# A change to a kernel

A Trainium2 kernel in raw Bass. Each change is traced through the code before it is run; then its result is given, and at the end why.

## The inputs

The reference program's inputs, by name, type and shape:

~~~text
x: float32 [6250, 32]
src: int32 [200000]
dst: int32 [200000]
edge_attr_3: float32 [200000, 3]
edge_attr_32: float32 [200000, 32]
L0_gnn_W: float32 [512, 32]
L0_gnn_b: float32 [32]
L1_gnn_w: float32 [4, 32, 32]
L1_gnn_fc_w: float32 [1, 64]
L1_gnn_fc_b: float32 [1]
L1_gnn_bias: float32 [32]
L2_gnn_W1a: float32 [32, 128]
L2_gnn_b1a: float32 [128]
L2_gnn_W2a: float32 [128, 32]
L2_gnn_b2a: float32 [32]
L2_gnn_W1b: float32 [32, 128]
L2_gnn_b1b: float32 [128]
L2_gnn_W2b: float32 [128, 32]
L2_gnn_b2b: float32 [32]
L3_gnn_lin0_w: float32 [32, 32]
L3_gnn_lin0_b: float32 [32]
L3_gnn_en1_w: float32 [128, 32]
L3_gnn_en1_b: float32 [128]
L3_gnn_en2_w: float32 [1024, 128]
L3_gnn_en2_b: float32 [1024]
L3_gnn_conv_bias: float32 [32]
L3_gnn_gru_wih: float32 [96, 32]
L3_gnn_gru_whh: float32 [96, 32]
L3_gnn_gru_bih: float32 [96]
L3_gnn_gru_bhh: float32 [96]
~~~

## The kernel

This version passes the check below. Parts that the changes do not touch are left out, as marked.

~~~python
import concourse.bass as bass
from concourse import mybir
from contextlib import ExitStack
F32 = mybir.dt.float32
I32 = mybir.dt.int32
I16 = mybir.dt.int16
ALU = mybir.AluOpType
ACT = mybir.ActivationFunctionType
AXX = mybir.AxisListType.X
P = 128
D = 32
ROW = 40
W_SRC, W_DST, W_SLO, W_DLO, W_A3, W_A32 = 0, 1, 2, 3, 4, 7
NY = 16
HEADS = 4
EH = 128
STEPS = 6
U = 4
Q = 4
JOIN = 4
SUB = 32
NEAR = 4
EROW = 136
E_ONE, E_SRC, E_DST, E_TO = EH, EH + 1, EH + 2, EH + 6
TAIL = EROW - EH
# ... lines 26 to 29 left out
    def __init__(self, engine, sem, base=0):
        self.engine, self.sem, self.base, self.n = engine, sem, base, 0
# ... lines 32 to 63 left out
def each_turn(engine, first, end, turn, join=JOIN):
# ... lines 65 to 79 left out
def spread(vector, parts=P):
    return vector.rearrange("(a f) -> a f", a=1).to_broadcast([parts, vector.shape[0]])
# ... lines 82 to 85 left out
        last = k.nc.tensor.matmul(flat[:, b * 512:(b + 1) * 512], k.zeros[:, 0:P], k.zeros[:, :],
                                  start=True, stop=True)
    last.then_inc(done, 1)
def layernorm_relu(k, step, x, h, big, small, squares_summed, scaled):
# ... lines 90 to 93 left out
    step(v.tensor_tensor(h[:, :, :], x[:, :, :], small[:, 0, :].unsqueeze(2).to_broadcast(wide), ALU.subtract))
# ... lines 95 to 99 left out
    step(v.tensor_tensor(h[:, :, :], h[:, :, :], small[:, 1, :].unsqueeze(2).to_broadcast(wide), ALU.mult))
# ... lines 101 to 104 left out
def load_and_prepare(k, a):
    nc = k.nc
    with ExitStack() as ctx:
        sb = lambda n, s, d=F32: ctx.enter_context(nc.sbuf_tensor(n, s, d))
        sem = semaphores(k, ctx)
        en1_rows = sb("en1_rows", [EH, D])
        en2_rows = sb("en2_rows", [P, D * D // P, EH])
        gru_rows = sb("gru_rows", [3 * D, 2, D])
        lin_rows = sb("lin_rows", [D, D])
        w0_rows = sb("w0_rows", [D, NY, D])
# ... lines 115 to 123 left out
        pad_made, turned, steps = sem("pad_made"), sem("turned"), sem("prep_steps")
# ... lines 125 to 128 left out
        def _(sp):
# ... lines 130 to 138 left out
            load(gru_b[:, 0, :], spread(a["L3_gnn_gru_bih"]))
            load(gru_b[:, 1, :], spread(a["L3_gnn_gru_bhh"]))
            load(fc[:, :], a["L1_gnn_fc_w"].to_broadcast([D, 2 * D]))
            load(w1_rows[:, :, :], a["L1_gnn_w"].rearrange("h f o -> f h o"))
            load(k.b0[:, :], spread(a["L0_gnn_b"]))
            load(k.w1[:, :], a["L1_gnn_w"].rearrange("h f o -> (h f) o"))
            load(k.fcb[:, :], spread(a["L1_gnn_fc_b"]))
            load(k.b1[:, :], spread(a["L1_gnn_bias"]))
            for n, s in enumerate("ab"):
# ... lines 148 to 150 left out
                load(k.b2out[:, n, :], spread(a[f"L2_gnn_b2{s}"]))
            load(k.lin_b[:, :], spread(a["L3_gnn_lin0_b"]))
# ... lines 153 to 184 left out
        def _(pe):
# ... lines 186 to 190 left out
            flip(tp[0:D, 2, 0:EH], en1_rows[:, :], k.ident[:, :])
            for s in range(2):
                flip(tp[0:D, 2, P + s * 96:P + s * 96 + 96], gru_rows[:, s, :], k.ident[0:96, 0:96])
            flip(tp[0:D, 3, 0:D], lin_rows[:, :], k.ident[0:D, 0:D]).then_inc(turned, 1)
        @block.vector
        def _(dve):
# ... lines 197 to 201 left out
            step(v.tensor_copy(k.w0[:, :].rearrange("i (o j) -> i j o", j=NY), w0_rows[:, :, :]))
            for s in range(2):
                step(v.tensor_tensor(w1_fc[:, :, :], w1_rows[:, :, :],
                                     fc[:, s * D:s * D + D].unsqueeze(1).to_broadcast([D, HEADS, D]), ALU.mult))
# ... lines 206 to 209 left out
            dve.wait_ge(turned, 1)
            for c in range(8):
                step(v.tensor_copy(k.w2[:, c * P:(c + 1) * P], tp[:, c // 4, c % 4 * P:c % 4 * P + P]))
            step(v.tensor_copy(k.en1[0:D, :], tp[0:D, 2, 0:EH]))
# ... lines 214 to 225 left out
    tiles, last, start = sb("tiles", [P, k.NB]), sb("last", [P, k.NB]), sb("start", [P, k.NB])
# ... lines 227 to 232 left out
def place_key(k, dve, step, s, tiles, counted, summed, numbered, table):
    v = k.nc.vector
    T1 = k.TC + 1
    part, rank, low, scanned, count, tiles_i, tile, last, start, tile_no, ended, of_tile, of_tile_i, mask, sums = tiles
# ... lines 237 to 253 left out
    with dve.Fori(0, k.NB) as b:
        turn = step.turn(b, 4)
        turn(v.tensor_scalar(mask[:, 0:T1], k.hi[:, s, :], k.iota[:, bass.ds(b, 1)], None, ALU.is_equal))
        turn(v.tensor_tensor_scan(scanned[:, :], k.ones[:, 0:1].to_broadcast([P, T1]), mask[:, 0:T1],
                                  start[:, bass.ds(b, 1)], ALU.mult, ALU.add))
        turn(v.tensor_tensor(mask[:, 0:T1], scanned[:, :], mask[:, 0:T1], ALU.mult))
        turn(v.tensor_tensor(rank[:, :], rank[:, :], mask[:, 0:T1], ALU.add))
    step.skip(4 * k.NB)
    wide = [P, k.BC, k.NB]
    step(v.tensor_tensor(ended[:, :, :], last[:, :].unsqueeze(1).to_broadcast(wide),
                         tile_no[:, :].unsqueeze(2).to_broadcast(wide), ALU.is_le))
    step(v.tensor_reduce(of_tile[:, :], ended[:, :, :], AXX, ALU.add))
    step(v.tensor_scalar(of_tile[:, :], of_tile[:, :], float(k.NB - 1), None, ALU.min))
    step(v.tensor_copy(of_tile_i[:, :], of_tile[:, :]))
    dve.sem_inc(table, 1)
    step(v.tensor_copy(part[:, :], rank[:, :]))
    step(v.tensor_scalar(k.keys[:, :], part[:, :], P - 1, None, ALU.bitwise_and))
    step(v.tensor_scalar(part[:, :], part[:, :], 7, None, ALU.logical_shift_right))
    step(v.tensor_copy(low[:, :], k.keys[:, :]))
    step(v.tensor_copy(rank[:, :], part[:, :]))
    step(v.scalar_tensor_tensor(low[:, :], low[:, :], float(k.NT), rank[:, :], ALU.mult, ALU.add))
    step(v.tensor_copy(k.place[:, s, :], low[:, :]))
def store_blocks(k, sp, s, of_tile_i, table, tabled):
    nc = k.nc
    sp.wait_ge(table, 1)
    with nc.allow_non_contiguous_dma(reason="a small table is turned"):
        sp.dma_start(k.block_dram[s].rearrange("(c p) -> p c", p=P), of_tile_i[:, :]).then_inc(tabled, 16)
    sp.wait_ge(tabled, 16)
    sp.dma_start(k.tile_block[0:1, s, U:U + k.BC * P], k.block_dram[s:s + 1, :]).then_inc(tabled, 16)
    sp.wait_ge(tabled, 32)
def count_up(k, pe, count, sums, counted, summed):
    pe.wait_ge(counted, 1)
    k.nc.tensor.matmul(sums[:, 0:k.NB], k.ones[:, :], count[:, :], start=True, stop=True)
    k.nc.tensor.matmul(sums[:, P:P + k.NB], k.below[:, :], count[:, :], start=True, stop=True).then_inc(summed, 1)
def number_tiles(k, pool, tile_no, numbered):
    k.nc.gpsimd.iota(tile_no[:, :], [[P, k.BC]], base=0, channel_multiplier=1,
                     allow_small_or_imprecise_dtypes=True).then_inc(numbered, 1)
def place_edges(k, a):
    nc, s = k.nc, 1
    T1 = k.TC + 1
    with ExitStack() as ctx:
        sb = lambda n, sh, d=F32: ctx.enter_context(nc.sbuf_tensor(f"p1_{n}", sh, d))
        sem = semaphores(k, ctx, "p1_")
        keys = sb("keys", [P, 2, T1], I32)
        tiles = place_tiles(k, sb, nc, ctx, s)
        part, count, tile_no, of_tile_i, sums = tiles[0], tiles[4], tiles[9], tiles[12], tiles[14]
        loaded, cleared, counted, summed = sem("keys_in"), sem("keys_cleared"), sem("counted"), sem("summed")
        steps, numbered, table, tabled = sem("place_steps"), sem("numbered"), sem("table"), sem("tabled")
        block = ctx.enter_context(nc.Block())
        @block.sync
        def _(sp):
            sp.wait_ge(cleared, 1)
            for h, name in enumerate(("src", "dst")):
                sp.dma_start(keys[:, h, 0:k.TC], a[name][0:k.TC * P].rearrange("(p t) -> p t", p=P)).then_inc(loaded, 16)
                sp.dma_start(keys[0:k.REM, h, k.TC:T1], column(a[name][k.TC * P:k.E])).then_inc(loaded, 16)
            store_blocks(k, sp, s, of_tile_i, table, tabled)
        @block.gpsimd
        def _(pool):
            number_tiles(k, pool, tile_no, numbered)
        @block.tensor
        def _(pe):
            count_up(k, pe, count, sums, counted, summed)
        @block.vector
        def _(dve):
            v = nc.vector
            step = Steps(dve, steps)
            step(v.memset(k.tile_block[0:1, :, 0:U], 0))
            v.memset(keys[:, :, k.TC:T1], k.NB * P).then_inc(cleared, 1)
            dve.wait_ge(loaded, 64)
            for h in (1, 0):
                step(v.tensor_scalar(part[:, :], keys[:, h, :], 7, None, ALU.logical_shift_right))
                step(v.tensor_copy(k.hi[:, h, :], part[:, :]))
                step(v.tensor_copy(k.words[:, :, h], keys[:, h, :]))
                step(v.tensor_scalar(part[:, :], keys[:, h, :], P - 1, None, ALU.bitwise_and))
                step(v.tensor_copy(k.words[:, :, 2 + h], part[:, :]))
# ... lines 329 to 335 stand in the diff
        sb = lambda n, sh, d=F32: ctx.enter_context(nc.sbuf_tensor(f"s{s}_{n}", sh, d))
        sem = semaphores(k, ctx, f"s{s}_")
        attr3 = sb("attr3", [P, k.TC + 1, 3])
        rows = [sb(f"rows{h}", [P, C, ROW]) for h in range(2)]
        to = [sb(f"to{h}", [P, C], I32) for h in range(2)]
        loaded = sem("attr3_in")
        attr_in = [sem(f"attr32_in{h}") for h in range(2)]
        packed, free, cleared = sem("packed"), sem("rows_free"), sem("rows_cleared")
        sent = k.sent
        started = sem("scatter_started")
        EACH = C * 16
        base = [0, 0] if s else [EACH * turns + 16, EACH * turns]
        if s:
            tiles = place_tiles(k, sb, nc, ctx, 0)
            count, tile_no, of_tile_i, sums = tiles[4], tiles[9], tiles[12], tiles[14]
            counted, summed = sem("counted"), sem("summed")
            steps, numbered, table, tabled = sem("place_steps"), sem("numbered"), sem("table"), sem("tabled")
        block = ctx.enter_context(nc.Block())
        main = a["edge_attr_32"][0:k.TC * P, :].rearrange("(p t) f -> p t f", p=P)
        @block.sync
        def _(sp):
            sp.dma_start(attr3[:, 0:k.TC, :], a["edge_attr_3"][0:k.TC * P, :].rearrange("(p t) f -> p t f", p=P)).then_inc(loaded, 16)
            sp.dma_start(attr3[0:k.REM, k.TC, :], a["edge_attr_3"][k.TC * P:k.E, :]).then_inc(loaded, 16)
            sp.wait_ge(cleared, 2)
            with sp.Fori(0, turns) as i:
                for h in range(2):
                    sp.wait_ge(free, 2 * i + h + 1)
                    sp.dma_start(rows[h][:, :, W_A32:W_A32 + D],
                                 main[:, bass.ds(i * (2 * C) + h * C, C), :]).then_inc(attr_in[h], 16)
            sp.wait_ge(free, 2 * turns + 1)
            sp.dma_start(rows[0][0:k.REM, 0, W_A32:W_A32 + D], a["edge_attr_32"][k.TC * P:k.E, :]).then_inc(attr_in[0], 16)
            if s:
                store_blocks(k, sp, 0, of_tile_i, table, tabled)
        @block.tensor
        def _(pe):
            if s:
                count_up(k, pe, count, sums, counted, summed)
        @block.vector
        def _(dve):
            v = nc.vector
            for h in range(2):
                v.memset(rows[h][:, :, :], 0.0).then_inc(cleared, 1)
            if s:
                place_key(k, dve, Steps(dve, steps), 0, tiles, counted, summed, numbered, table)
        @block.gpsimd
        def _(pool):
            g = nc.gpsimd
            def scatter(h, n, parts=P):
                for u in range(n):
                    g.indirect_dma_start(k.edges[s], bass.IndirectOffsetOnAxis(ap=to[h][0:parts, u:u + 1], axis=0),
                                         rows[h][0:parts, u, :], None).then_inc(sent[h], 16)
            if s:
                number_tiles(k, pool, tile_no, numbered)
            pool.wait_ge(k.padded, 2 * Q * Q * 16)
            with pool.Fori(0, turns) as i:
                for h in range(2):
                    pool.wait_ge(packed, 2 * i + h + 1)
                    pool.wait_ge(attr_in[h], 16 * i + 16)
                    pool.sem_inc(started, 1)
                    scatter(h, C)
            pool.wait_ge(packed, 2 * turns + 1)
            pool.wait_ge(attr_in[0], 16 * turns + 16)
            scatter(0, 1, k.REM)
            pool.wait_ge(sent[0], base[0] + EACH * turns + 16)
            pool.wait_ge(sent[1], base[1] + EACH * turns)
        @block.scalar
        def _(act):
            a_ = nc.scalar
            def pack(h, at, n, parts=P):
                a_.activation(rows[h][0:parts, 0:n, 0:4], k.words[0:parts, at, :], ACT.Copy)
                a_.activation(rows[h][0:parts, 0:n, W_A3:W_A3 + 3], attr3[0:parts, at, :], ACT.Copy)
                a_.activation(to[h][0:parts, 0:n], k.place[0:parts, s, at], ACT.Copy).then_inc(packed, 1)
            def turn(i, opening=False):
                for h in range(2):
                    if not opening:
                        act.wait_ge(sent[h], EACH * i + base[h])
                        act.sem_inc(free, 1)
                    pack(h, bass.ds(i * (2 * C) + h * C, C), C)
# ... lines 414 to 422 left out
def read_sorted(k):
    nc = k.nc
    C = k.NT // Q // Q
    with ExitStack() as ctx:
        sb = lambda n, s, d=F32: ctx.enter_context(nc.sbuf_tensor(n, s, d))
        sem = semaphores(k, ctx)
        rows = [[sb(f"sorted{s}{h}", [P, C, ROW]) for h in range(2)] for s in range(2)]
        vec = sb("vec", [P, C, 3])
        sq = sb("vec_sq", [P, C, 3])
        cross = sb("vec_cross", [P, C, 3])
        t = sb("harm_t", [P, C, 6])
        harm = [sb(f"harm{h}", [P, C, NY]) for h in range(2)]
# ... lines 435 to 437 left out
        n = k.NT // C
# ... lines 439 to 442 left out
        def _(sp):
            with sp.Fori(0, n // 2) as i:
                for h in range(2):
                    sp.wait_ge(used, 2 * i + h + 1)
                    for s in range(2):
                        sp.dma_start(rows[s][h][:, :, :], view[s][:, bass.ds((2 * i + h) * C, C), :]).then_inc(rows_in[h], 16)
        @block.scalar
        def _(act):
            with act.Fori(0, n // 2) as i:
                for h in range(2):
# ... lines 453 to 455 left out
                    act.dma_start(k.harm_dram.rearrange("p (t j) -> p t j", j=NY)[:, bass.ds((2 * i + h) * C, C), :],
                                  harm[h][:, :, :]).then_inc(stored, 16)
                    act.wait_ge(stored, (2 * i + h + 3) * 16)
        @block.vector
        def _(dve):
# ... lines 461 to 465 left out
            with dve.Fori(0, n // 2) as i:
                for h in range(2):
                    c = 2 * i + h
                    step = Steps(dve, steps, c * K)
                    at = bass.ds(c * C, C)
# ... lines 471 to 483 left out
                    step(v.tensor_tensor(vec[:, :, :], raw, t[:, :, 0].unsqueeze(2).to_broadcast([P, C, 3]), ALU.mult))
# ... lines 485 to 498 left out
                    o = lambda j: harm[h][:, :, j]
# ... lines 500 to 517 left out
def refine_edges(k):
    nc, s = k.nc, 1
    NT, NW, NB = k.NT, k.NW, k.NB
# ... lines 521 to 526 left out
    with ExitStack() as ctx:
# ... lines 528 to 535 left out
        before = sb("before", [P, P])
# ... lines 537 to 558 left out
        def _(sp):
            sp.dma_start(blk_i[:, :], k.block_dram[s:s + 1, :].to_broadcast([P, k.BC * P])).then_inc(loaded, 16)
            with nc.allow_non_contiguous_dma(reason="a small table is turned"):
# ... lines 562 to 566 left out
            for n, what in enumerate((starts, firsts)):
                sp.dma_start(what[:, :], k.start_dram[n:n + 1, :].to_broadcast([P, NW])).then_inc(loaded, 16)
            sp.wait_ge(listed, 1)
            with nc.allow_non_contiguous_dma(reason="small tables are turned"):
# ... lines 571 to 623 left out
        def _(dve):
# ... lines 625 to 641 left out
            step(v.tensor_tensor(in_block[:, :, :], blk_of[:, :].unsqueeze(2).to_broadcast(wide),
                                 k.iota[:, 0:NB].unsqueeze(1).to_broadcast(wide), ALU.is_equal))
# ... lines 644 to 667 left out
            step(v.scalar_tensor_tensor(start[0:NB, :], tiles_of[0:NB, 0:1].to_broadcast([NB, KINDS]), float(P), start[0:NB, :], ALU.mult, ALU.add))
# ... lines 669 to 675 left out
            for n in range(KINDS):
# ... lines 677 to 679 left out
                v.tensor_copy(wide_start[n % 2][0:NB, :], start[0:NB, n:n + 1].to_broadcast([NB, P])).then_inc(spread_out, 1)
# ... lines 681 to 694 left out
            for n in range(PIECES):
# ... lines 696 to 700 left out
                v.tensor_copy(whole[:, :, E_SRC - EH], k.other[s][:, at]).then_inc(tail_made, 1)
                v.tensor_copy(whole[:, :, E_TO - EH], place[:, at]).then_inc(tail_made, 1)
                v.tensor_tensor(rows[:, :, E_DST - EH:E_DST - EH + NEAR], ends[:, at].unsqueeze(2).to_broadcast(wide),
                                k.iota[:, 0:NEAR].unsqueeze(1).to_broadcast(wide), ALU.subtract).then_inc(tail_made, 1)
# ... lines 705 to 721 left out
            step(v.tensor_tensor(nodes[:, :, :], node[:, :].unsqueeze(2).to_broadcast(wide), k.iota[:, 0:NEAR].unsqueeze(1).to_broadcast(wide), ALU.add))
# ... lines 723 to 732 left out
def project_nodes(k, name, src, rhs, width, sinks, sink, finish=None, store=None):
    nc, G = k.nc, k.G
    with ExitStack() as ctx:
        sb = lambda n, s, d=F32: ctx.enter_context(nc.sbuf_tensor(f"{name}_{n}", s, d))
        pb = lambda n, s: ctx.enter_context(nc.psum_tensor(f"{name}_{n}", s, F32))
        sem = semaphores(k, ctx, f"{name}_")
        group, flat = sb("group", [P, G, D]), sb("flat", [D, G * P])
        turned_ps, product = pb("turned_ps", [D, 1024]), pb("product", [P, 512])
        copied, turned, flattened = sem("copied"), sem("turned"), sem("flattened")
        multiplied, sunk, steps, stored = sem("multiplied"), sem("sunk"), sem("steps"), sem("stored")
        block = ctx.enter_context(nc.Block())
        @block.gpsimd
        def _(pool):
            with pool.Fori(0, k.NG) as g:
                pool.wait_ge(turned, g + 1)
                nc.gpsimd.tensor_copy(group[:, :, :], src[:, bass.ds(g * G, G), :]).then_inc(copied, 1)
        @block.tensor
        def _(pe):
            pe.sem_inc(turned, 1)
            with pe.Fori(0, k.NG) as g:
# ... lines 753 to 755 left out
                last.then_inc(turned, 1)
# ... lines 757 to 761 left out
                last.then_inc(multiplied, 1)
        @block.scalar
        def _(act):
            act.sem_inc(multiplied, 1)
            with act.Fori(0, k.NG) as g:
                act.wait_ge(turned, g + 2)
                act.wait_ge(multiplied, g + 1)
                nc.scalar.activation(flat[:, :], turned_ps[:, 0:G * P], ACT.Copy).then_inc(flattened, 1)
        @block.vector
        def _(dve):
# ... lines 772 to 774 left out
            with dve.Fori(0, k.NG) as g:
                dve.wait_ge(multiplied, g + 2)
# ... lines 777 to 791 left out
def harmonic_table(k):
    nc, G = k.nc, k.G
    with ExitStack() as ctx:
        sb = lambda n, s, d=F32: ctx.enter_context(nc.sbuf_tensor(n, s, d))
        sem = semaphores(k, ctx)
        group, flat, wide = sb("t0_group", [P, G, D]), sb("t0_flat", [D, G * P]), sb("t0_wide", [P, 2, G, NY * D])
        turned_ps = ctx.enter_context(nc.psum_tensor("t0_turned", [D, 1024], F32))
        product = ctx.enter_context(nc.psum_tensor("t0_product", [P, 6, 512], F32))
        copied, turned, flattened = sem("t0_copied"), sem("t0_turned_s"), sem("t0_flattened")
        multiplied, taken, stored = sem("t0_multiplied"), sem("t0_taken"), sem("t0_stored")
# ... lines 802 to 804 left out
        def _(pool):
            with pool.Fori(0, k.NG) as g:
                pool.wait_ge(turned, g + 1)
                nc.gpsimd.tensor_copy(group[:, :, :], k.H[:, bass.ds(g * G, G), :]).then_inc(copied, 1)
        @block.tensor
        def _(pe):
            pe.sem_inc(turned, 1)
            pe.sem_inc(taken, 6)
            with pe.Fori(0, k.NG) as g:
# ... lines 814 to 816 left out
                last.then_inc(turned, 1)
                pe.wait_ge(flattened, g + 1)
                for j in range(G):
                    pe.wait_ge(taken, g * G + j + (6 if j == 0 else 1))
                    nc.tensor.matmul(product[:, j % 6, :], flat[:, j * P:(j + 1) * P], k.w0[:, :],
                                     start=True, stop=True).then_inc(multiplied, 1)
        @block.scalar
        def _(act):
            with act.Fori(0, k.NG) as g:
                act.wait_ge(turned, g + 2)
                act.wait_ge(taken, g * G + 6)
                nc.scalar.activation(flat[:, :], turned_ps[:, 0:G * P], ACT.Copy).then_inc(flattened, 1)
        @block.vector
        def _(dve):
            dve.sem_inc(stored, 16)
            for g in range(k.NG):
                if g >= 1:
                    dve.wait_ge(stored, g * 16)
                for j in range(G):
                    dve.wait_ge(multiplied, g * G + j + 1)
                    nc.vector.tensor_copy(wide[:, g % 2, j, :], product[:, j % 6, :]).then_inc(taken, 1)
        @block.sync
        def _(sp):
            for g in range(k.NG):
                sp.wait_ge(taken, 6 + (g + 1) * G)
                sp.dma_start(out[:, g * G:(g + 1) * G, :], wide[:, g % 2, :, :]).then_inc(stored, 16)
                sp.wait_ge(stored, 16 * (g + 2))
def gather_all(k, pool, s, free, copied, passed, started, index, table, into, landed, base, before=0, written=None):
    g = k.nc.gpsimd
    fills = before // (k.TURNS * Q) * (2 * k.TURNS + 1)
    def fill(h, t):
        pool.sem_inc(passed, 1)
        g.tensor_copy(index[h][:, :], k.other[s][:, bass.ds(t, 2 * U)]).then_inc(copied, 1)
    def turn(i, opening=False):
        for q in range(Q):
            pool.wait_ge(free, i * Q + (q + before + 1))
            if written:
                pool.sem_inc(passed, 1)
                pool.wait_ge(written[q], 16 * i + 16)
            pool.wait_ge(copied, i * 2 + (fills + q // 2 + 1))
            pool.sem_inc(started, 1)
            for u in range(U):
                at = q % 2 * U + u
                g.indirect_dma_start(into[q][:, u, :], None, table,
                                     bass.IndirectOffsetOnAxis(ap=index[q // 2][:, at:at + 1], axis=0)).then_inc(landed[q], 16)
            if q == 0:
                if base or not opening:
                    for other in (2, 3):
                        pool.wait_ge(landed[other], i * (16 * U) + base)
                fill(1, i * (Q * U) + 2 * U)
            if q == 2:
                for other in (0, 1):
                    pool.wait_ge(landed[other], i * (16 * U) + (base + 16 * U))
                fill(0, i * (Q * U) + Q * U)
    if base:
        for q in range(2):
            pool.wait_ge(landed[q], base)
    fill(0, 0)
    turn(0, opening=True)
    each_turn(pool, 1, k.TURNS, turn)
    pool.wait_ge(copied, fills + (2 * k.TURNS + 1))
def one_hot_away(k, s, c, hot, near):
    for u in range(U):
        last = k.nc.scalar.activation(hot[:, u, :], k.iota[:, :], ACT.Abs, bias=k.neglo[s][:, bass.ds(c * U + u, 1)])
    last.then_inc(near, 1)
def one_hot_of(k, hot):
    return k.nc.scalar.activation(hot[:, :, :], hot[:, :, :], ACT.Relu, bias=1.0, scale=-1.0)
def blocks_of(k, engine, s, c):
    _, at = k.nc.values_load_multi_w_load_instructions(
        k.tile_block[0:1, s, bass.ds(c * U + U, U)], engines=(engine.engine,), min_val=0, max_val=k.NB - 1,
        skip_runtime_bounds_check_because="the block of a tile is its node's number divided by 128, and NB blocks hold all nodes")
    return at
def harmonic_layer(k):
    nc, s = k.nc, 1
    with ExitStack() as ctx:
        sb = lambda n, sh, d=F32: ctx.enter_context(nc.sbuf_tensor(n, sh, d))
        pb = lambda n, sh: ctx.enter_context(nc.psum_tensor(n, sh, F32))
        sem = semaphores(k, ctx)
        index = [sb(f"h_index{h}", [P, 2 * U], I32) for h in range(2)]
        got = [sb(f"h_got{q}", [P, U, NY * D]) for q in range(Q)]
        harm = [sb(f"h_harm{q}", [P, U, NY]) for q in range(Q)]
        attr = [sb(f"h_attr{q}", [P, U, D]) for q in range(Q)]
        hot = [sb(f"h_hot{q}", [P, U, P]) for q in range(Q)]
        msg = [sb(f"h_msg{q}", [P, U, D]) for q in range(Q)]
        hidden = [sb(f"h_hidden{q}", [P, U * EH]) for q in range(Q)]
        turned = [sb(f"h_turned{q}", [D + 1, U * P]) for q in range(2)]
        product = [sb(f"h_product{h}", [P, U, NY * D]) for h in range(2)]
        big, small = sb("ln_big1", [P, k.NB, D]), sb("ln_small1", [P, 2, k.NB])
        sums = pb("h_sums", [P, 2048])
        turned_ps = pb("h_turned_ps", [D, U * P])
        harm_ps = pb("h_harm_ps", [P, 512])
        hidden_ps = [pb(f"h_hidden_ps{h}", [P, U * P]) for h in range(2)]
        free, copied, passed, started = (sem(f"h_{n}") for n in ("free", "copied", "passed", "started"))
        landed, base = k.landed, k.landed_base
        loaded = [sem(f"h_loaded{q}") for q in range(Q)]
        stored = [sem(f"h_stored{q}") for q in range(Q)]
        near, made, flipped, flat = sem("h_near"), sem("h_made"), sem("h_flipped"), sem("h_flat")
        hidden_done, hidden_made, multiplied, msg_made = sem("h_hid_done"), sem("h_hid_made"), sem("h_multiplied"), sem("h_msg_made")
        spread, ones_set = sem("h_spread"), sem("h_ones_set")
        steps, squares_summed, scaled = sem("h_steps"), sem("squares_summed1"), sem("scaled1")
        rows = k.edges[s].rearrange("(p t) w -> p t w", p=P)
        block = ctx.enter_context(nc.Block())
        @block.sync
        def _(sp):
            def turn(i):
                for q in range(Q):
                    c = i * Q + q
                    sp.wait_ge(free, c + 1)
                    sp.dma_start(harm[q][:, :, :], k.harm_dram.rearrange("p (t j) -> p t j", j=NY)[:, bass.ds(c * U, U), :]).then_inc(loaded[q], 16)
                    sp.dma_start(attr[q][:, :, :], rows[:, bass.ds(c * U, U), W_A32:W_A32 + D]).then_inc(loaded[q], 16)
            each_turn(sp, 0, k.TURNS, turn)
        @block.gpsimd
        def _(pool):
            gather_all(k, pool, s, multiplied, copied, passed, started, index, k.harm_table, got, landed, base)
        @block.scalar
        def _(act):
            for q in range(Q):
                act.sem_inc(stored[q], 16)
            act.sem_inc(flat, 1)
            def turn(i):
                for q in range(Q):
# ... lines 938 to 946 stand in the diff
                    one_hot_of(k, hot[q]).then_inc(made, 1)
                    act.wait_ge(hidden_done, c + 1)
                    act.wait_ge(stored[q], 16 * i + 16)
                    nc.scalar.activation(hidden[q][:, :], hidden_ps[q % 2][:, :], ACT.Relu).then_inc(hidden_made, 1)
                    act.wait_ge(hidden_made, c + 1)
                    act.dma_start(k.hid_dram[:, bass.ds(c * (U * EH), U * EH)], hidden[q][:, :]).then_inc(stored[q], 16)
            each_turn(act, 0, k.TURNS, turn)
            for q in range(Q):
                act.wait_ge(stored[q], 16 * (k.TURNS + 1))
            layernorm_root(k, act, small, squares_summed, scaled)
        @block.tensor
        def _(pe):
            pe.sem_inc(free, Q)
            zero_psum(k, sums, 4, steps)
            def flip(i, q):
                pe.wait_ge(loaded[q], 32 * i + 32)
                pe.wait_ge(flat, i * Q + (q + 1))
                for u in range(U):
                    last = nc.tensor.transpose(turned_ps[:, u * P:(u + 1) * P], attr[q][:, u, :], k.ident[:, :])
                last.then_inc(flipped, 1)
            def hide(i, q):
                pe.wait_ge(flat, i * Q + (q + 2))
                for u in range(U):
                    last = nc.tensor.matmul(hidden_ps[q % 2][:, u * EH:(u + 1) * EH], turned[q % 2][:, u * P:(u + 1) * P],
                                            k.en1[:, :], start=True, stop=True)
                last.then_inc(hidden_done, 1)
            def sum_up(i, q):
                c = i * Q + q
                at = blocks_of(k, pe, s, c)
                pe.wait_ge(made, c + 1)
                pe.wait_ge(msg_made, c + 3)
                for u in range(U):
                    last = nc.tensor.matmul(sums[:, bass.ds(at[u] * D, D)], hot[q][:, u, :], msg[q][:, u, :],
                                            start=False, stop=True, skip_group_check=True)
                last.then_inc(free, 1)
            def turn(i, opening=False):
                for q in range(Q):
                    flip(i, q)
                    if q >= 1:
                        sum_up(i, q - 1)
                    elif not opening:
                        sum_up(i - 1, Q - 1)
                    hide(i, q)
            pe.wait_ge(ones_set, 2)
            turn(0, opening=True)
            each_turn(pe, 1, k.TURNS, turn)
            sum_up(k.TURNS - 1, Q - 1)
        @block.vector
        def _(dve):
            v = nc.vector
            for h in range(2):
                v.memset(turned[h][D:D + 1, :], 1.0).then_inc(ones_set, 1)
            dve.sem_inc(msg_made, 2)
            dve.sem_inc(multiplied, Q)
            def turn(i):
                for q in range(Q):
                    c = i * Q + q
                    dve.wait_ge(msg_made, c + 1)
                    dve.wait_ge(landed[q], i * (16 * U) + (base + 16 * U))
                    dve.wait_ge(spread, c + 1)
# ... lines 1007 to 1013 stand in the diff
                    v.tensor_reduce(msg[q][:, :, :].rearrange("p u o -> p (u o)"),
                                    product[q % 2][:, :, :].rearrange("p u (o j) -> p (u o) j", j=NY), AXX, ALU.add).then_inc(msg_made, 1)
            each_turn(dve, 0, k.TURNS, turn)
            dve.wait_ge(free, k.TURNS * Q + Q)
            step = Steps(dve, steps, 1)
            step(v.tensor_tensor(k.X[:, :, :], k.X[:, :, :], sums[:, 0:k.NB * D].rearrange("p (b f) -> p b f", f=D), ALU.add))
            step(v.tensor_tensor(k.X[:, :, :], k.X[:, :, :], k.b0[:, :].unsqueeze(1).to_broadcast([P, k.NB, D]), ALU.add))
            layernorm_relu(k, step, k.X, k.H, big, small, squares_summed, scaled)
    k.landed_base += 1 * k.TURNS * 16 * U
def attention_tables(k):
    nc = k.nc
    with ExitStack() as ctx:
        sb = lambda n, s, d=F32: ctx.enter_context(nc.sbuf_tensor(n, s, d))
        sem = semaphores(k, ctx)
        least = sb("at_least", [P, 2])
        table = sb("at_table", [P, k.NB, D + HEADS])
        moved = sb("at_moved", [P, k.NB, HEADS])
        row = sb("at_row", [1, 2])
        ps = ctx.enter_context(nc.psum_tensor("at_ps", [P, 512], F32))
        steps, ready, turned, reduced, spread_s, stored = (sem(f"at_{n}") for n in ("steps", "ready", "turned", "reduced", "spread", "stored"))
        half = k.scores[:, :, HEADS:2 * HEADS]
        block = ctx.enter_context(nc.Block())
        @block.vector
        def _(dve):
            v = nc.vector
            step = Steps(dve, steps)
            step(v.tensor_copy(table[:, :, 0:D], k.H[:, :, :]))
            step(v.tensor_copy(table[:, :, D:D + HEADS], half))
            step(v.tensor_copy(moved[:, :, :], half))
            v.tensor_reduce(least[:, 0:1], moved[:, :, :].rearrange("p b h -> p (b h)"), AXX, ALU.min).then_inc(ready, 1)
            dve.wait_ge(turned, 1)
            v.tensor_reduce(row[:, 0:1], ps[0:1, 0:P], AXX, ALU.min).then_inc(reduced, 1)
            dve.wait_ge(spread_s, 1)
            step(v.tensor_scalar(k.least[:, 0:1], ps[:, 256:257], -1.0, 1.0, ALU.mult, ALU.add))
            step(v.memset(k.most[:, :, :], 0.0))
            dve.sem_inc(ready, 1)
        @block.tensor
        def _(pe):
            pe.wait_ge(ready, 1)
            nc.tensor.transpose(ps[0:1, 0:P], least[:, 0:1], k.ident[:, :]).then_inc(turned, 1)
            pe.wait_ge(reduced, 1)
            nc.tensor.matmul(ps[:, 256:257], k.ones[0:1, :], row[0:1, 0:1], start=True, stop=True).then_inc(spread_s, 1)
        @block.sync
        def _(sp):
            sp.wait_ge(ready, 2)
            sp.dma_start(rows_of(k.near_table), table[:, :, :]).then_inc(stored, 16)
            sp.wait_ge(stored, 16)
def attention_maxima(k):
    nc, s = k.nc, 0
    HALF, PAIRS, F = U // 2, 2, D + HEADS
    with ExitStack() as ctx:
        sb = lambda n, sh, d=F32: ctx.enter_context(nc.sbuf_tensor(n, sh, d))
        pb = lambda n, sh: ctx.enter_context(nc.psum_tensor(n, sh, F32))
        sem = semaphores(k, ctx)
        index = [sb(f"m_index{h}", [P, 2 * U], I32) for h in range(2)]
        got = [sb(f"m_got{q}", [P, U, F]) for q in range(Q)]
        hot = [sb(f"m_hot{q}", [P, U, P]) for q in range(Q)]
        diag = [sb(f"m_diag{h}", [P, HALF, HEADS, P]) for h in range(4)]
        moved = sb("m_moved", [P, 2, U, HEADS])
        best = [sb(f"m_best{h}", [P, U * HEADS]) for h in range(2)]
        spread_ps = [pb(f"m_spread{h}", [P, HALF, HEADS * P]) for h in range(2)]
        ident_ps = pb("m_ident", [P, 512])
        copied, passed, started, ident_made = (sem(f"m_{n}") for n in ("copied", "passed", "started", "ident_made"))
        landed, base = k.landed, k.landed_base
        stored = [sem(f"m_stored{q}") for q in range(Q)]
        near, made, shifted, diag_made, spread_s, taken, kept = (sem(f"m_{n}") for n in ("near", "made", "shifted", "diag_made", "spread", "taken", "kept"))
        block = ctx.enter_context(nc.Block())
        @block.sync
        def _(sp):
            def turn(i):
                for q in range(Q):
                    c = i * Q + q
                    sp.wait_ge(landed[q], i * (16 * U) + (base + 16 * U))
                    sp.dma_start(k.near_rows[:, bass.ds(c * (U * F), U * F)],
# ... lines 1088 to 1097 left out
        def _(act):
            nc.scalar.activation(ident_ps[:, 0:P], k.ident[:, :], ACT.Copy).then_inc(ident_made, 1)
# ... lines 1100 to 1123 left out
        def _(dve):
# ... lines 1125 to 1128 left out
            def spread(i, q, h):
                dve.wait_ge(shifted, i * Q + (Q + q + 1))
                v.tensor_tensor(diag[q % 2 * PAIRS + h][:, :, :, :].rearrange("p u h e -> p (u h) e"),
                                ident_ps[:, 0:P].unsqueeze(1).to_broadcast(wide),
                                moved[:, q % 2, h * HALF:(h + 1) * HALF, :].rearrange("p u h -> p (u h)").unsqueeze(2).to_broadcast(wide),
# ... lines 1134 to 1147 left out
            def turn(i, first=False):
                for q in range(Q):
# ... lines 1150 to 1153 left out
                    for h in range(PAIRS):
                        if some:
                            take(*before, h)
                        spread(i, q, h)
# ... lines 1158 to 1184 left out
def attention_layer(k):
# ... lines 1186 to 1188 left out
    with ExitStack() as ctx:
        sb = lambda n, sh, d=F32: ctx.enter_context(nc.sbuf_tensor(n, sh, d))
        pb = lambda n, sh: ctx.enter_context(nc.psum_tensor(n, sh, F32))
# ... lines 1192 to 1198 left out
        turned_ps = [pb(f"a_turned_ps{h}", [P, U * P]) for h in range(2)]
        own_ps = [pb(f"a_own_ps{h}", [P, 512]) for h in range(2)]
        sums = [pb(f"a_sums{h}", [P, U, 256]) for h in range(2)]
# ... lines 1202 to 1205 left out
        near, made, turned, flat, owned, steps, summed = (
            sem(f"a_{n}") for n in ("near", "made", "turned", "flat", "owned", "steps", "summed"))
# ... lines 1208 to 1213 left out
        def _(sp):
            def turn(i, opening=False):
                for q in range(Q):
# ... lines 1217 to 1222 left out
                    sp.dma_start(inner[q][:, :, 0:EH], k.hid_dram[:, bass.ds(c * (U * EH), U * EH)].rearrange("p (u f) -> p u f", u=U)
                                 ).then_inc(inner_in[q], 16)
                    sp.dma_start(inner[q][:, :, EH:EROW], k.tail_dram[:, bass.ds(c * (U * TAIL), U * TAIL)].rearrange("p (u f) -> p u f", u=U)
# ... lines 1226 to 1243 left out
        def _(act):
# ... lines 1245 to 1251 left out
            def flatten(i, q):
                c = i * Q + q
                act.wait_ge(turned, c + 1)
                a_.activation(cold[q % 2][:, :, :].rearrange("p u e -> p (u e)"), turned_ps[q % 2][:, :], ACT.Copy).then_inc(flat, 1)
# ... lines 1256 to 1273 left out
        def _(pe):
            t_ = nc.tensor
            def turn_over(i, q):
# ... lines 1277 to 1281 left out
                last.then_inc(turned, 1)
# ... lines 1283 to 1312 left out
        def _(dve):
# ... lines 1314 to 1327 left out
            def weigh(i, q):
# ... lines 1329 to 1331 left out
                for u in range(U):
                    wide = [P, HEADS, D]
                    last = v.tensor_tensor(p[:, u, 0:HEADS * D].rearrange("p (h f) -> p h f", h=HEADS),
                                           f[:, u, 0:D].unsqueeze(1).to_broadcast(wide),
                                           p[:, u, HEADS * D:W].unsqueeze(2).to_broadcast(wide), ALU.mult)
# ... lines 1337 to 1366 left out
def attention_output(k):
    nc, G = k.nc, k.G
    with ExitStack() as ctx:
# ... lines 1370 to 1376 left out
        ready, turned, flattened, multiplied, steps = (sem(f"o_{n}") for n in ("ready", "turned_s", "flattened", "multiplied", "steps"))
# ... lines 1378 to 1381 left out
        def _(dve):
# ... lines 1383 to 1386 left out
            with dve.Fori(0, k.NG) as g:
                turn = step.turn(g, K)
                for j in range(G):
                    wide = [P, HEADS, D]
                    turn(v.tensor_tensor(group[:, j, :].rearrange("p (h f) -> p h f", h=HEADS),
                                         k.pooled[:, bass.ds(g * G + j, 1), 0:HEADS * D].rearrange("p a (h f) -> p (a h) f", h=HEADS),
                                         share[:, bass.ds(g * G + j, 1), :].rearrange("p a h -> p (a h)").unsqueeze(2).to_broadcast(wide), ALU.mult))
                dve.sem_inc(ready, 1)
                dve.wait_ge(multiplied, g + 1)
                x = k.X[:, bass.ds(g * G, G), :]
                turn(v.tensor_tensor(x, x, product[:, 0:G * D].rearrange("p (j f) -> p j f", f=D), ALU.add))
                turn(v.tensor_tensor(x, x, k.b1[:, :].unsqueeze(1).to_broadcast([P, G, D]), ALU.add))
# ... lines 1399 to 1402 left out
        def _(pe):
            with pe.Fori(0, k.NG) as g:
# ... lines 1405 to 1407 left out
                last.then_inc(turned, 1)
# ... lines 1409 to 1411 left out
                last.then_inc(multiplied, 1)
        @block.scalar
        def _(act):
            with act.Fori(0, k.NG) as g:
                act.wait_ge(turned, g + 1)
                nc.scalar.activation(flat[:, :], turned_ps[:, 0:G * P], ACT.Copy).then_inc(flattened, 1)
            layernorm_root(k, act, small, squares_summed, scaled)
def node_networks(k):
    nc, G = k.nc, k.G
    half = G * P // 2
    with ExitStack() as ctx:
# ... lines 1423 to 1430 left out
        copied, turned, flattened, first_done, first_made, second_done, steps, stored = (
# ... lines 1432 to 1434 left out
        def _(pool):
            with pool.Fori(0, k.NG) as g:
                pool.wait_ge(turned, g + 1)
                nc.gpsimd.tensor_copy(group[:, :, :], k.H[:, bass.ds(g * G, G), :]).then_inc(copied, 1)
        @block.tensor
        def _(pe):
            pe.sem_inc(turned, 1)
            pe.sem_inc(steps, 2)
            with pe.Fori(0, k.NG) as g:
# ... lines 1444 to 1446 left out
                last.then_inc(turned, 1)
# ... lines 1448 to 1461 left out
        def _(act):
            with act.Fori(0, k.NG) as g:
                act.wait_ge(turned, g + 2)
                nc.scalar.activation(flat[:, :], turned_ps[:, 0:G * P], ACT.Copy).then_inc(flattened, 1)
                act.wait_ge(first_done, g + 1)
                for n in range(2):
                    last = nc.scalar.activation(inner[:, n, :].rearrange("p (m e) -> p m e", m=2), inner_ps[:, n, :, 0:half],
                                                ACT.Relu, bias=k.b2in[:, n:n + 1])
                last.then_inc(first_made, 1)
        @block.vector
        def _(dve):
            with dve.Fori(0, k.NG) as g:
                dve.wait_ge(second_done, g + 1)
                for n, to in enumerate((k.first, second)):
                    nc.vector.tensor_tensor(to[:, bass.ds(g * G, G), :], outer_ps[:, n, 0:G * D].rearrange("p (j f) -> p j f", f=D),
                                            k.b2out[:, n, :].unsqueeze(1).to_broadcast([P, G, D]), ALU.add).then_inc(steps, 1)
# ... lines 1478 to 1482 left out
def gating_layer(k):
    nc, W = k.nc, 2 * D
    with ExitStack() as ctx:
        sb = lambda n, sh, d=F32: ctx.enter_context(nc.sbuf_tensor(n, sh, d))
        pb = lambda n, sh: ctx.enter_context(nc.psum_tensor(n, sh, F32))
# ... lines 1488 to 1496 left out
        sums = [pb(f"g_sums{h}", [P, 512]) for h in range(2)]
# ... lines 1498 to 1600 left out
def edge_conditioned_layer(k, out):
# ... lines 1602 to 1604 left out
    FULL = EH + 1
    PER = P // NEAR
# ... lines 1607 to 1611 left out
    with ExitStack() as ctx:
# ... lines 1613 to 1620 left out
        spread = [sb(f"e_spread{b}", [P, U, NEAR * D]) for b in range(4)]
        outer = [sb(f"e_outer{h}", [P, PER, FULL]) for h in range(2)]
        turned = [sb(f"e_turned{h}", [P, D, PER * NEAR]) for h in range(2)]
# ... lines 1624 to 1644 left out
        r_turned, r_flat, r_done, r_squashed, r_fresh, r_tanh, r_next, r_steps = (
            sem(f"er_{n}") for n in ("turned", "flat", "done", "squashed", "fresh", "tanh", "next", "steps"))
# ... lines 1647 to 1659 left out
        def _(sp):
            n = k.NI
            with nc.allow_non_contiguous_dma(reason="small tables"):
# ... lines 1663 to 1666 left out
                sp.dma_start(base_i[:, :], each_base.to_broadcast([P, IG])).then_inc(tables_in, 16)
                sp.dma_start(free[:, :], k.free_dram[0:chunks].rearrange("(a n) -> a n", a=1)).then_inc(tables_in, 16)
                sp.dma_start(nodes[:, :], k.node_dram[0:n].rearrange("(a n) -> a n", a=1).to_broadcast([P, n])).then_inc(tables_in, 16)
# ... lines 1670 to 1719 left out
        def _(act):
# ... lines 1721 to 1723 left out
            def take_outer(r, t, n):
# ... lines 1725 to 1730 left out
                a_.activation(outer[h][:, at:at + U, :],
                              outer_ps[:, n % 2 * 1024:(n % 2 + 1) * 1024].rearrange("p (x f) -> p x f", x=U)[:, :, 0:FULL],
                              ACT.Copy).then_inc(outer_out, 1)
            def take_turned(r, t, n):
# ... lines 1735 to 1739 left out
                a_.activation(turned[h][:, :, at:at + U * NEAR],
                              turn_ps[:, n % 2 * 512:(n % 2 + 1) * 512].rearrange("p (x i) -> p i x", i=D),
                              ACT.Copy).then_inc(turned_out, 1)
            def take_msg(r, t, h):
# ... lines 1744 to 1746 left out
                a_.activation(msg[h][:, :], msg_ps, ACT.Copy).then_inc(msg_out, 1)
# ... lines 1748 to 1760 left out
            with act.Fori(0, STEPS) as r:
# ... lines 1762 to 1766 left out
                def flatten(g):
                    a_.activation(flat[g % 2][0:D, :], total[:, g * G * P:(g + 1) * G * P], ACT.Relu, bias=k.conv_b[:, 0:1])
                    act.wait_ge(r_turned, r * k.NG + (g + 1))
                    a_.activation(flat[g % 2][D:W, :], turned_ps[g % 2][0:D, :], ACT.Copy).then_inc(r_flat, 1)
# ... lines 1771 to 1799 left out
        def _(pe):
            t_ = nc.tensor
            def multiply(r, t, n, at):
# ... lines 1803 to 1805 left out
                for x in range(U):
                    to = n % 2 * 1024 + x * 256
                    last = t_.matmul(outer_ps[:, to:to + FULL], spread[n % 4][:, x, :],
# ... lines 1809 to 1818 left out
            def sum_up(r, t, h, piece):
# ... lines 1820 to 1823 left out
                for i in range(D * piece // PIECES, D * (piece + 1) // PIECES):
                    t_.matmul(msg_ps, turned[h][:, i, :], k.w2[:, i * D:(i + 1) * D], start=i == 0, stop=False)
# ... lines 1826 to 1886 left out
        def _(dve):
            v = nc.vector
            def expand(r, t, n, at):
# ... lines 1890 to 1892 left out
                for x in range(U):
                    item = t * (2 * PER) + (n * U + x)
                    ends = ring[:, bass.ds(at[x], 1), E_DST:E_DST + NEAR].rearrange("p a f -> p (a f)")
                    last = v.scalar_tensor_tensor(
                        spread[n % 4][:, x, :].rearrange("p (j i) -> p j i", j=NEAR),
                        ends.unsqueeze(2).to_broadcast(wide), nodes[:, bass.ds(item, 1)],
                        got[:, bass.ds(at[x], 1), :].to_broadcast(wide), ALU.is_equal, ALU.mult)
# ... lines 1900 to 1904 left out
            def part_plain(r, t, h):
# ... lines 1906 to 1909 left out
                v.tensor_tensor(plain[h][:, :, :], outer[h][:, :, EH].unsqueeze(2).to_broadcast(wide),
                                k.of_near[:, :].unsqueeze(1).to_broadcast(wide), ALU.mult).then_inc(plain_made, 1)
# ... lines 1912 to 1977 left out
def build(nc, a, out):
# ... lines 1979 to 1982 left out
    k.harm_dram = dram("harmonics", [P, k.NT * NY])
    k.block_dram = dram("tile_blocks", [2, k.BC * P], I32)
    k.harm_table = dram("harmonic_table", [k.NP, NY * D])
# ... lines 1986 to 1989 left out
    k.hid_dram = dram("edge_hidden", [P, k.NT * EH])
# ... lines 1991 to 1996 left out
    with ExitStack() as ctx:
# ... lines 1998 to 2002 left out
        k.w0, k.b0 = sb("w0", [D, NY * D]), sb("b0", [P, D])
# ... lines 2004 to 2006 left out
        k.lin, k.lin_b, k.en1 = sb("lin", [D, D]), sb("lin_b", [P, D]), sb("en1", [D + 1, EH])
        k.w2, k.en2_b, k.conv_b = sb("w2", [EH, D * D]), sb("en2_b", [P, D]), sb("conv_b", [D, 1])
# ... lines 2009 to 2050 left out
        def relu_of_sum(v, step, g, product):
            step(v.tensor_tensor(k.H[:, g, :], product, k.lin_b[:, :].unsqueeze(1).to_broadcast([P, k.G, D]), ALU.add))
# ... lines 2053 to 2066 left out
~~~

## The check

Each version is built for the chip and then run in the instruction-level simulator with its race detector on. The run must end, and the outputs must be finite and agree with the reference within bounds. A version can fail by a data race, a semaphore race, a deadlock, NaN or inf, wrong values, a read of memory that it has not written, or a refusal by the build. The simulator fills memory that was never written with NaN and refuses most reads of bytes that still belong to an earlier tile.

## Change 1, to the kernel above

~~~diff
--- before.py
+++ after.py
@@ -329,7 +329,7 @@
             place_key(k, dve, step, s, tiles, counted, summed, numbered, table)
 def sort_edges(k, a, s):
     nc = k.nc
-    C = 11 if s else 71
+    C = 11
     turns = k.TC // (2 * C)
     assert turns * 2 * C == k.TC
     with ExitStack() as ctx:
@@ -938,9 +938,9 @@
                     c = i * Q + q
                     act.wait_ge(free, c + 1)
                     one_hot_away(k, s, c, hot[q], near)
-                    act.wait_ge(multiplied, c + Q)
+                    act.wait_ge(multiplied, c + (Q - 1))
                     act.wait_ge(loaded[q], 32 * i + 32)
-                    nc.scalar.activation(harm_ps[:, 0:U * NY], harm[q][:, :, :].rearrange("p u j -> p (u j)"), ACT.Copy).then_inc(spread, 1)
+                    nc.scalar.activation(harm_ps[:, q % 2 * (U * NY):(q % 2 + 1) * (U * NY)], harm[q][:, :, :].rearrange("p u j -> p (u j)"), ACT.Copy).then_inc(spread, 1)
                     act.wait_ge(flipped, c + 1)
                     nc.scalar.activation(turned[q % 2][0:D, :], turned_ps[:, :], ACT.Copy).then_inc(flat, 1)
                     act.wait_ge(near, c + 1)
@@ -1007,7 +1007,7 @@
                     for u in range(U):
                         last = v.tensor_tensor(product[q % 2][:, u, :].rearrange("p (o j) -> p o j", j=NY),
                                                got[q][:, u, :].rearrange("p (o j) -> p o j", j=NY),
-                                               harm_ps[:, u * NY:(u + 1) * NY].unsqueeze(1).to_broadcast([P, D, NY]), ALU.mult)
+                                               harm_ps[:, (q % 2 * U + u) * NY:(q % 2 * U + u + 1) * NY].unsqueeze(1).to_broadcast([P, D, NY]), ALU.mult)
                     last.then_inc(multiplied, 1)
                     dve.wait_ge(multiplied, c + (Q + 1))
                     dve.wait_ge(free, c + 1)
~~~

### Trace

1. The diff, hunk by hunk.
 - `C = 11` in `sort_edges`: changes `turns`, `rows[h]`, `to[h]`, `EACH`, and the counts of `packed`, `free`, `attr_in`, `sent` for s=0.
 - ScalarE in `harmonic_layer`: the wait on `multiplied` drops from c+4 to c+3, and the write to `harm_ps` alternates between columns 0:64 and 64:128.
 - VectorE: the read of `harm_ps` alternates likewise.

2. Does C = 11 divide for s=0? The passing code asserts `turns * 2 * C == k.TC` with 11 and with 71, so TC is a multiple of 22 and of 142, hence of 1562. With TC = 1562, `turns` becomes 71 for s=0 as well. The assertion holds.

3. Does `base` for s=0 still equal what s=1 left in `k.sent`? It is `EACH * turns + 16` and `EACH * turns`. For s=1 the loop adds 176·71 = 12496, plus 16 on `sent[0]`. For s=0 the old formula gave 1136·11 = 12496 and the new gives 176·71 = 12496, in general 8·TC. The bases agree.

4. Are the s=0 row buffers recycled safely? For a later turn ScalarE waits `sent[h]` at `EACH * i + base[h]`: i=1 needs base+176, exactly 11 DMAs; i=70 needs base+12320. Only then are `free` raised and `pack` run. The load waits `free` 2i+h+1, and the scatter waits `packed` 2i+h+1 and `attr_in` 16i+16. The tail uses 2·71+1 and 16·71+16. All follow `turns`; buffers shrink. Lines 414 to 422 are left out, but the visible formulas stay consistent.

5. Do the `harm_ps` indices match? U·NY = 64. For q=0 and 2 the write covers 0:64 and u=3 reads 48:64. For q=1 and 3 the write covers 64:128 and u=0 reads 64:80, u=3 reads 112:128. Q is even, so parity continues over turns. VectorE waits `spread` c+1, so each half is written before it is read.

6. Can ScalarE overwrite a half still in use? VectorE first adds Q = 4 to `multiplied`; tile j brings it to j+5. For c=0 the wait is 3 and for c=1 it is 4, both met by the seed. For c=2 it is 5, after tile 0; for c=10 it is 13, after tile 8. Tile c-2, the previous owner of the same half, is finished. Byte reuse closes there, on the last tile too.

7. Did the stronger wait protect other buffers? `turned[q % 2]` is written after `flipped` c+1; that flip follows hide(c-2) on TensorE, whose matmuls complete in order. `hidden_ps[q % 2]` is rewritten after `flat` c+2, which follows ScalarE's wait for `hidden_made` of c-1. `hot[q]` and `harm[q]` wait `free` c+1, which needs sum_up(c-4) and therefore `msg_made` of that tile. None needs the removed ordering.

8. What about banks? `harm_ps = pb("h_harm_ps", [P, 512])` is 2048 bytes per partition, one bank. Both halves lie in it, on all 128 partitions. The Trainium skill's PSUM page says ScalarE and VectorE touching one bank and quadrant together raise a collision even at disjoint columns, with wrong reads and dropped writes.

9. Is anything ordering the write of c against the read of c-1? Take c=1: `multiplied` 4 is met by the seed. ScalarE's preceding waits are `loaded`, `flipped`, `near`, `hidden_done`, `stored`, `hidden_made` and `free`; `free` 2 is met by TensorE's seed of 4. None depends on VectorE's multiplication of tile 0. VectorE meanwhile waits `landed[0]` and `spread` 1, then reads columns 0:64 in four instructions, while ScalarE may write 64:128. For c=10, `multiplied` 13 orders only tile 8, and `free` 11 needs sum_up(6); tile 9's reads remain unordered. The old c+4 ordered tile c-1.

10. Could timing hide it? When ScalarE is held by `multiplied`, its write falls during VectorE's reduction of c-2, which uses SBUF. When it is held by loads or gathers, overlap is open, at c=1 above all. PSUM space is unchanged at 4+1+1+2 = 8 banks.

11. Forecast: the sort change closes and the column arithmetic is right, but the halves share one bank with ScalarE writing and VectorE reading unordered from c=1 on. A PSUM bank conflict is the expected first failure; a pass would require the checker to compare bytes only or the two never to overlap.

Verdict before the run: it fails with a data race (chance of passing: 24 in 100).

### Result

The version failed with a data race.

~~~text
PsumBankConflict: PSUM bank conflict (core 0): Activation WRITE(h_harm_ps) and the earlier DVE READ(h_harm_ps) both use PSUM bank 5, partitions 0-31, and nothing orders them: the earlier instruction is DVE instruction #1521 and engine Activation is only synchronized with DVE instructions through #1517.
Prior Instruction I-6291 : DVE TensorTensor out=[dt.float32@h_product0_set+1536:[[2048, 128], [1, 512]]] in=[dt.float32@h_got0_set+1536:[[2048, 128], [1, 512]], dt.float32@h_harm_ps_set+48:[[512, 128], [0, 32], [1, 16]]] op=AluOpType.mult  update:S[h_multiplied]++1
Current Instruction I-4237 : ACT Activation wait:S[h_loaded1]>=R[Activation_tmp_4181] out=[dt.float32@h_harm_ps_set+64:[[512, 128], [1, 64]]] in=[dt.float32@h_harm1_set:[[64, 128], [1, 64]], 0, 1, 0] func=ActivationFunctionType.Copy  update:S[h_spread]++1
~~~

## Trying a fix

Steps 8 and 9 found it: Activation's write at `h_harm_ps` +64 for q=1 meets DVE #1521, tile 0's u=3 read at +48, in bank 5; synchronization reaches only #1517. The halves need storage outside one bank; PSUM is full, so SBUF keeps the relaxed wait.

~~~diff
--- before.py
+++ after.py
@@ -905,5 +905,5 @@
         sums = pb("h_sums", [P, 2048])
         turned_ps = pb("h_turned_ps", [D, U * P])
-        harm_ps = pb("h_harm_ps", [P, 512])
+        harm_ps = sb("h_harm_ps", [P, 2 * U * NY])
         hidden_ps = [pb(f"h_hidden_ps{h}", [P, U * P]) for h in range(2)]
         free, copied, passed, started = (sem(f"h_{n}") for n in ("free", "copied", "passed", "started"))
~~~

SBUF has no such bank rule, and the two 64-column halves are disjoint bytes. `spread` orders each read after its write; `multiplied` at c+3 orders reuse after tile c-2. One PSUM bank is released. The new cost is 512 bytes per SBUF partition, whose headroom rests on left-out allocations, so an allocation refusal is the main risk. A later fault hidden by this first one is the smaller risk. Chance of passing: 84 in 100.

The patched version passed the check.

The run confirms that moving `harm_ps` to SBUF cures the fault and fits; it was not run on a chip. The sort change, both halves and the looser wait stay. The PSUM copy is given up: each multiply now has two SBUF inputs. "need storage outside one bank" is too strong: restoring `c + Q` would also order the pair.

## Why change 1 failed

The deciding rule, one bank and quadrant without order, is in the message and the Trainium skill's PSUM page. By that page, a write and a read that overlap there on a chip raise a collision, and the read mostly gets wrong data. In the passing kernel `act.wait_ge(multiplied, c + Q)` protected these lines, since it waited for tile c-1's multiplies.

The trace in hindsight. Steps 8 and 9 decided it. Step 8's "dropped writes" does not fit this pair: by the same page, a write colliding only with a read landed intact.

Step 11 is false where a pass would need "the two never to overlap": the message objects that "nothing orders them" and counts synchronized instructions, so separation in time alone would not satisfy it. Step 10's "Could timing hide it?" rests on that view, and its "at c=1 above all" is a guess about timing. Step 10 is also false on ScalarE being "held by `multiplied`" and writing during the reduction of c-2: the seed meets the wait for c=0 and c=1, and from c=2 on ScalarE has already waited in tile c-1, through `hidden_done`, for hide(c-1), which follows sum_up(c-2) on TensorE and so the finished reduction that raised `msg_made` for tile c-2.

The result settles that for these two engines' accesses in PSUM the checker works by bank, not bytes. Step 4 leans on lines left out, 414 to 422; the failing message says nothing on it, but the patched version passed with `C = 11` in place.

To carry over. When a PSUM buffer is split into alternating halves and the wait on its reader is loosened by a tile, check whether the halves share a bank and a 32-partition quadrant: if they do, accesses to them by two engines, here the read of the previous tile and the next write, must still be ordered, even at disjoint columns.
